# A change to a kernel

A Trainium2 kernel in raw Bass. Each change is traced through the code before it is run; then its result is given, and at the end why.

## The inputs

From the reference program:

~~~python
kernel_name = 'mk_gnn_preln_d2_gnn_r8_67fe4c'
~~~

The reference program's inputs, by name, type and shape:

~~~text
x: float32 [1024, 512]
src: int32 [33792]
dst: int32 [33792]
L0_gnn_Wq: float32 [512, 512]
L0_gnn_bq: float32 [512]
L0_gnn_Wk: float32 [512, 512]
L0_gnn_bk: float32 [512]
L0_gnn_Wv: float32 [512, 512]
L0_gnn_bv: float32 [512]
L1_gnn_alpha: float32 []
L1_gnn_W: float32 [512, 512]
L1_gnn_b: float32 [512]
~~~

## The kernel

This version passes the check below. Parts that the changes do not touch are left out, as marked.

~~~python
import concourse.bass as bass
from concourse import mybir
from contextlib import ExitStack
F32 = mybir.dt.float32
F32R = mybir.dt.float32r
BF16 = mybir.dt.bfloat16
I32 = mybir.dt.int32
I8 = mybir.dt.int8
ALU = mybir.AluOpType
ACT = mybir.ActivationFunctionType
AX = mybir.AxisListType
P = 128
N, D, E = 1024, 512, 33792
NT = N // P
KD = D // P
ET = E // P
HALF = N // 2
NEG = -1.0e6
EPS = 1e-5
SCALE = 1.0 / float(D) ** 0.5
WIN = 24
GRP = 64
NG = N // GRP
TPB = 33
WSTEP, WBACK = 4, 10
EXACT = 4096
BATCH = 4
NB = ET // BATCH
RING = 4
def window(t):
    return min(max(P * (t // TPB) + WSTEP * (t % TPB) - WBACK, 0), N - WIN)
def pieces(t):
    w = window(t)
    return [(g, max(w, GRP * g), min(w + WIN, GRP * g + GRP)) for g in range(w // GRP, (w + WIN - 1) // GRP + 1)]
FIRST = {g: min(t for t in range(ET) if any(p[0] == g for p in pieces(t))) for g in range(NG)}
LAST = {g: max(t for t in range(ET) if any(p[0] == g for p in pieces(t))) for g in range(NG)}
PLAN = [(("Ma", 0), 3, None, 0), (("Ma", 1), 0, None, 2),
        (("M", 0), 1, None, 2), (("M", 1), 1, 0, 1), (("M", 2), 1, 1, 1), (("M", 3), 0, 2, 1),
        (("g", 0), 1, 3, 3), (("G", 0), 1, 4, 2), (("u", 0), 1, 5, 2), (("G", 1), 1, 6, 2), (("G", 2), 0, 7, 2),
        (("G", 3), 0, None, 3), (("G", 4), 0, None, 3), (("G", 5), 0, None, 3), (("G", 6), 0, None, 3),
        (("G", 7), 0, None, 2),
        (("V", 0), 0, None, 4), (("V", 1), 0, None, 4), (("V", 2), 0, None, 5), (("V", 3), 0, None, 4),
        (("V", 4), 0, None, 5), (("V", 5), 0, None, 4), (("V", 6), 0, None, NB), (("V", 7), 0, None, 0)]
LATE = 3
WARM = 36
START = 1
def schedule():
    groups, at, rounds, tiles, degrees, dots = [[("splitw", 0)]], 0, 0, 0, 0, 0
    for step, norms, tile, batches in PLAN:
        group = []
        for _ in range(norms):
            group += [(what, rounds - lag) for lag, what in enumerate(("sum", "squares", "rows")) if 0 <= rounds - lag < NT]
            rounds += 1
        if step == ("M", 1):
            group.append(("gsum", 0))
        if step == ("u", 0):
            group.append(("usum", 0))
        if step in (("G", 2), ("G", 3)):
            group.append(("wv", step[1] - 2))
        if step[0] == "G" and step[1]:
            group += [("c", n) for n in (range(dots, NT) if step[1] == 2 * KD - 1 else (dots,))]
            dots = group[-1][1] + 1
        group.append(step)
        if tile is not None:
            group.append(("T", tile))
            tiles += 1
        if at < min(at + batches, NB):
            group.append(("count", at, min(at + batches, NB)))
            at = group[-1][2]
        if degrees < 2 and tiles == NT and at > LAST[NG // 2 * (degrees + 1) - 1] // BATCH + LATE:
            group.append(("deg", degrees))
            degrees += 1
        groups.append(group)
    assert at == NB and rounds == NT + 2 and dots == NT
    groups.append([("deg", q) for q in range(degrees, 2)])
    return groups
GROUPS = schedule()
STEPS = [s for group in GROUPS for s in group]
VSTEPS = [s for group in GROUPS[:1] for s in group]
VSTEPS += [s for group in GROUPS[1:] for s in sorted(group, key=lambda s: s[0] != "count")]
def kept(a, b):
    return [g for g in range(NG) if a <= LAST[g] // BATCH < b]
PROJ = [s for s in STEPS if s[0] in ("M", "u", "g", "G", "V")]
NPROJ = len(PROJ)
def hi_before(n):
    return sum(s[0] in ("M", "u", "G", "V") for s in PROJ[:n])
def gnn_kernel(nc, x_d, src_d, dst_d, wqT_d, wkT_d, wv_d, wT_d, bq_d, bk_d, bv_d, b_d, alpha_d, out_d):
    with ExitStack() as ctx:
        base = ctx.enter_context(nc.sbuf_tensor("arena", [P, 53150], F32))
        top = nc.sbuf_base
        start = top - 53150 * 4
        at = [start + (-start) % 32]
        def region(nbytes):
            a = at[0]
            at[0] += (nbytes + 31) // 32 * 32
            assert at[0] <= top, (at[0], top)
            return a
        def place(name, shape, dt, offset):
            return nc.alloc_sbuf_tensor_at(name, shape, dt, offset=offset)
        def small(name, shape, dt):
            size = 2 if dt == BF16 else 4
            for s in shape[1:]:
                size *= s
            return place(name, shape, dt, region(size))
        KB = 1024
        r_hT, r_G, r_V, r_A = (region(32 * KB) for _ in range(4))
        r_x, r_W0, r_W2, r_W1, r_R = region(16 * KB), region(16 * KB), region(16 * KB), region(16 * KB), region(8 * KB)
        hT = [place("hT_hi", [P, KD, N], F32R, r_hT), place("hT_lo", [P, KD, N], F32R, r_hT + 16 * KB)]
        agT = [place("agT_hi", [P, KD, N], F32R, r_hT), place("agT_lo", [P, KD, N], F32R, r_hT + 16 * KB)]
        GT = [place("GT_hi", [P, NT, KD, P], F32R, r_G), place("GT_lo", [P, NT, KD, P], F32R, r_G + 16 * KB)]
        h2 = [place("h2_hi", [P, NT, D], F32R, r_G), place("h2_lo", [P, NT, D], F32R, r_G + 16 * KB)]
        wq_raw = place("wq_raw", [P, KD, D], F32, r_G + 24 * KB)
        wk_raw = place("wk_raw", [P, KD, D], F32, r_G + 8 * KB)
        g_terms, u_terms = place("g_terms", [P, KD, D], F32, r_G + 16 * KB), wq_raw
        t_g = g_terms[:, 0, :]
        V = [place("V_hi", [P, NT, D], F32R, r_V), place("V_lo", [P, NT, D], F32R, r_V + 16 * KB)]
        h1 = place("h1", [P, NT, D], F32, r_V)
        wk = [place("wk_hi", [P, KD, D], F32R, r_V + 16 * KB), place("wk_lo", [P, KD, D], F32R, r_V + 24 * KB)]
        o_sb = place("o_sb", [P, NT, D], F32, r_V)
        A = place("A", [P, NT, N], F32R, r_A)
        A_f = A[:, :, :].bitcast(F32)
        A_i = A[:, :, :].bitcast(I32)
        R = place("R", [P, NT, N], I8, r_R)
        bv_sb, u_sb, uh, t_u = (place(n, [P, D], F32, r_R + 2 * KB * i) for i, n in enumerate(("bv_sb", "u_sb", "uh", "t_u")))
        xs = place("xs", [P, NT, D], F32, r_x)
        wq = [place("wq_hi", [P, KD, D], F32R, r_W0), place("wq_lo", [P, KD, D], F32R, r_W0 + 8 * KB)]
        wv = [place("wv_hi", [P, KD, D], F32R, r_W0), place("wv_lo", [P, KD, D], F32R, r_W0 + 8 * KB)]
        wv_raw = place("wv_raw", [P, KD, D], F32, r_W0 + 8 * KB)
        KEY = 1280
# ... lines 130 to 134 left out
        M = [place("M_hi", [P, KD, D], F32R, r_W2), place("M_lo", [P, KD, D], F32R, r_W2 + 8 * KB)]
# ... lines 136 to 165 left out
        bn = small("bn", [P, NT, 6], F32)
        mv = small("mv", [P, NT, 2], F32)
        xsum, xsq, nmean = (small(n, [P, NT], F32) for n in ("xsum", "xsq", "nmean"))
        nhalf = small("nhalf", [P, 1], F32)
        var_e, rstd, nmr = (small(n, [P, 2, NT], F32) for n in ("var_e", "rstd", "nmr"))
# ... lines 171 to 175 left out
        bank = [ctx.enter_context(nc.psum_tensor(f"bank{i}", [P, 512], F32)) for i in range(8)]
        def sem(name):
            return ctx.enter_context(nc.semaphore(name))
        ld_edges, ld_wv, ld_wt = (sem(n) for n in ("ld_edges", "ld_wv", "ld_wt"))
        ld_wq, ld_wk = ([sem(f"{n}{q}") for q in range(2)] for n in ("ld_wq", "ld_wk"))
        ld_x = [sem(f"ld_x{i}") for i in range(4)]
# ... lines 182 to 188 left out
        w_lo = sem("w_lo")
# ... lines 190 to 192 left out
        summed, centred, squared, stats = sem("summed"), sem("centred"), sem("squared"), sem("stats")
        normed, relu = sem("normed"), sem("relu")
        hT_ps, hT_hi, hT_lo = sem("hT_ps"), sem("hT_hi"), sem("hT_lo")
        proj, proj_hi, proj_lo = sem("proj"), sem("proj_hi"), sem("proj_lo")
# ... lines 197 to 210 left out
        def part(T, hl, *ix):
            return T[hl].__getitem__(ix)
        def f(ap):
            return ap.bitcast(F32)
        def bcast(ap, dim, n):
            return ap.unsqueeze(dim).broadcast_to([*ap.shape[:dim], n, *ap.shape[dim:]])
        def proj_index(step):
            return PROJ.index(step)
        block = ctx.enter_context(nc.Block())
        @block.sync
        def _(sp):
            for q in range(2):
                for raw, w_d, loaded in ((wq_raw, wqT_d, ld_wq), (wk_raw, wkT_d, ld_wk)):
                    sp.dma_start(raw[:, 2 * q:2 * q + 2, :],
                                 w_d[2 * q * P:(2 * q + 2) * P, :].rearrange("(k p) n -> p k n", p=P)).then_inc(loaded[q], 16)
# ... lines 226 to 228 left out
            for i in range(4):
                sp.dma_start(xs[:, 2 * i:2 * i + 2, :],
                             x_d[2 * i * P:(2 * i + 2) * P, :].rearrange("(t p) n -> p t n", p=P)).then_inc(ld_x[i], 16)
            sp.dma_start(bv_sb[:, :], bv_d.partition_broadcast(P)).then_inc(ld_bv, 16)
            sp.wait_ge(proj, KD)
            sp.dma_start(wv_raw[:, :, :], wv_d.rearrange("(k p) n -> p k n", p=P)).then_inc(ld_wv, 16)
            sp.wait_ge(proj, NPROJ)
            sp.dma_start(b_sb[:, :], b_d.partition_broadcast(P)).then_inc(ld_b, 16)
            sp.wait_ge(counts_final, 1)
            sp.wait_ge(res_ready, NT)
            sp.dma_start(wt_raw[:, :, :], wT_d.rearrange("(k p) n -> p k n", p=P)).then_inc(ld_wt, 16)
            for n, (j, cols) in enumerate(OUT):
                sp.wait_ge(out_ready, n + 1)
                sp.dma_start(out_d[j * P:(j + 1) * P, cols], o_sb[:, j, cols]).then_inc(stored, 16)
            sp.wait_ge(stored, 16 * len(OUT))
        @block.gpsimd
        def _(pool):
            chain = [0]
            def link(ins):
                chain[0] += 1
                ins.then_inc(pool_chain, 1)
                pool.wait_ge(pool_chain, chain[0])
            def weight_lo(n, hl, raw, q, done):
                ks = slice(2 * q, 2 * q + 2)
                pool.wait_ge(w_hi, n)
                nc.gpsimd.tensor_tensor(hl[1][:, ks, :], raw[:, ks, :], f(hl[0][:, ks, :]), ALU.subtract).then_inc(done, 1)
            nc.gpsimd.memset(f(ones_r[:, :]), 1.0).then_inc(consts, 1)
            nc.gpsimd.iota(iota_i[:, 0:NT * WIN], [[1, NT * WIN]], base=0, channel_multiplier=0).then_inc(consts, 1)
            nc.gpsimd.iota(win_i[:, :], [[P, ET // TPB], [WSTEP, TPB]], base=-WBACK, channel_multiplier=0).then_inc(consts, 1)
            link(nc.gpsimd.memset(ident[:, :], 0.0))
            nc.gpsimd.affine_select(out=ident[:, :], in_=ident[:, :], compare_op=ALU.not_equal, fill=1.0, base=0,
                                    pattern=[[-1, P]], channel_multiplier=1).then_inc(consts, 1)
            nc.gpsimd.memset(nhalf[:, :], -0.5).then_inc(consts, 1)
            link(nc.gpsimd.iota(iotaG[:, :, :].bitcast(I32), [[N, NT], [1, GRP]], base=0, channel_multiplier=0))
            nc.gpsimd.tensor_copy(iotaG[:, :, :], iotaG[:, :, :].bitcast(I32)).then_inc(consts, 1)
            weight_lo(4, wk, wk_raw, 1, wk_lo)
            def tile_sum(out, terms, n, done):
                pool.wait_ge(term, KD * n)
                link(nc.gpsimd.tensor_tensor(terms[:, 0:2, :], terms[:, 0:2, :], terms[:, 2:4, :], ALU.add))
                nc.gpsimd.tensor_tensor(out, terms[:, 0, :], terms[:, 1, :], ALU.add).then_inc(done, 1)
            def minus_mean(t):
                pool.wait_ge(summed, t + 1)
                nc.gpsimd.tensor_scalar(nmean[:, t:t + 1], xsum[:, t:t + 1], -1.0 / D, None, ALU.mult).then_inc(centred, 1)
            def inverse_deviation(layer, t):
                link(nc.gpsimd.tensor_tensor(rstd[:, layer, t:t + 1], var_e[:, layer, t:t + 1], nhalf[:, :], ALU.pow))
            def norm0(t):
                pool.wait_ge(squared, t + 1)
                link(nc.gpsimd.tensor_scalar(var_e[:, 0, t:t + 1], xsq[:, t:t + 1], 1.0 / D, EPS, ALU.mult, ALU.add))
                inverse_deviation(0, t)
                nc.gpsimd.tensor_tensor(nmr[:, 0, t:t + 1], nmean[:, t:t + 1], rstd[:, 0, t:t + 1], ALU.mult).then_inc(normed, 1)
            def norm1(t):
                pool.wait_ge(stats, t + 1)
                link(nc.gpsimd.tensor_scalar(var_e[:, 1, t:t + 1], mv[:, t, 1:2], EPS, None, ALU.add))
                inverse_deviation(1, t)
                nc.gpsimd.tensor_scalar(nmr[:, 1, t:t + 1], mv[:, t, 0:1], rstd[:, 1, t:t + 1], -1.0,
                                        ALU.mult, ALU.mult).then_inc(normed, 1)
            def add_bv(t):
                pool.wait_ge(relu, t + 1)
                nc.gpsimd.tensor_tensor(xs[:, t, :], xs[:, t, :], bv_sb[:, :], ALU.add).then_inc(res_ready, 1)
            pool.wait_ge(consts, 5)
            for step, n, *to in STEPS:
                if step == "sum":
                    minus_mean(n)
                elif step == "squares":
                    norm0(n)
                elif step == "wv":
                    weight_lo(5 + n, wv, wv_raw, n, wv_lo)
                elif step == "gsum":
                    tile_sum(t_g, g_terms, 1, g_sum)
                elif step == "usum":
                    tile_sum(t_u[:, :], u_terms, 2, u_sum)
                elif step == "V":
                    if n == 0:
                        pool.wait_ge(ld_bv, 16)
                    add_bv(n)
                elif step == "count":
                    for g in kept(n, to[0]):
                        pool.wait_ge(count_kept, g + 1)
                        if g == NG // 2:
                            pool.wait_ge(deg_ps, 1)
                        cols = slice(g * GRP, (g + 1) * GRP)
                        link(nc.gpsimd.tensor_tensor(dfold[:, :, :], A_f[:, 0:4, cols], A_f[:, 4:8, cols], ALU.add))
                        link(nc.gpsimd.tensor_tensor(dfold[:, 0:2, :], dfold[:, 0:2, :], dfold[:, 2:4, :], ALU.add))
                        part = slice(g % (NG // 2) * GRP, (g % (NG // 2) + 1) * GRP)
                        nc.gpsimd.tensor_tensor(dpart[:, part], dfold[:, 0, :], dfold[:, 1, :], ALU.add).then_inc(deg_part, 1)
                        pool.wait_ge(deg_part, g + 1)
            pool.wait_ge(ld_b, 32)
            link(nc.gpsimd.tensor_scalar(b_sb[:, :], b_sb[:, :], alpha[:, :], None, ALU.mult))
            def fill(i):
                if i >= 2:
                    pool.wait_ge(pT_ps, 2 * (i - 1))
                else:
                    link(nc.gpsimd.memset(pr[i][:, :], 0.0))
                nc.gpsimd.tensor_scalar(pr[i % 2][:, :], pr[i % 2][:, :], 0.0, negc[:, i:i + 1],
                                        ALU.mult, ALU.add).then_inc(filled, 1)
            pool.wait_ge(c_ready, 1)
            pool.wait_ge(proj, NPROJ)
            fill(0)
            fill(1)
            for i in range(1, NT + 2):
                if i + 1 < NT:
                    fill(i + 1)
                if i >= 2:
                    norm1(i - 2)
                    pool.wait_ge(relu, NT + i - 1)
                    link(nc.gpsimd.tensor_tensor(xs[:, i - 2, :], xs[:, i - 2, :], b_sb[:, :], ALU.add))
                    nc.gpsimd.tensor_tensor(xs[:, i - 2, :], xs[:, i - 2, :], h2f[i % 2][:, :],
                                            ALU.add).then_inc(res2_ready, 1)
        @block.scalar
        def _(act):
            act.dma_start(bqk[:, 0, :], bq_d).then_inc(ld_bqk, 16)
            act.dma_start(bqk[:, 1, :], bk_d).then_inc(ld_bqk, 16)
            act.dma_start(alpha[:, :], alpha_d.partition_broadcast(P)).then_inc(ld_b, 16)
            groups = [0]
            his = [0]
            def norm_relu(layer, t, out):
                act.wait_ge(normed, layer * NT + t + 1)
                nc.scalar.activation(out, xs[:, t, :], ACT.Relu, bias=nmr[:, layer, t:t + 1],
                                     scale=rstd[:, layer, t:t + 1]).then_inc(relu, 1)
            for step, n, *to in STEPS:
                if step == "splitw":
                    for q in range(2):
                        ks = slice(2 * q, 2 * q + 2)
                        act.wait_ge(ld_wq[q], 16)
                        nc.scalar.activation(wq[0][:, ks, :], wq_raw[:, ks, :], ACT.Copy, scale=SCALE).then_inc(w_hi, 1)
                        act.wait_ge(ld_wk[q], 16)
                        nc.scalar.activation(wk[0][:, ks, :], wk_raw[:, ks, :], ACT.Copy).then_inc(w_hi, 1)
                        if q == 0:
                            act.wait_ge(consts, 2)
                            nc.scalar.activation(iotaL[:, :, :], bcast(iota_i[:, 0:P], 2, BATCH), ACT.Copy).then_inc(tables, 1)
                            nc.scalar.activation(iotaW[:, :, :], bcast(iota_i[:, 0:NT * WIN], 2, BATCH), ACT.Copy,
                                                 bias=1.0).then_inc(tables, 1)
                    act.wait_ge(vec_ready, 1)
                    for k in range(KD):
                        nc.scalar.activation(g_terms[:, k, :], wk_raw[:, k, :], ACT.Copy,
                                             scale=bqk_s[:, 0, k:k + 1]).then_inc(term, 1)
                elif step == "usum":
                    act.wait_ge(w_lo, 3)
                    for k in range(KD):
                        nc.scalar.activation(u_terms[:, k, :], wq_raw[:, k, :], ACT.Copy,
                                             scale=bqk_s[:, 1, k:k + 1]).then_inc(term, 1)
                elif step == "sum":
                    if n % 2 == 0:
                        act.wait_ge(ld_x[n // 2], 16)
                    nc.scalar.activation(h1[:, n, :], xs[:, n, :], ACT.Copy, accum_out=xsum[:, n:n + 1]).then_inc(summed, 1)
                elif step == "squares":
                    act.wait_ge(centred, n + 1)
                    nc.scalar.activation(h1[:, n, :], xs[:, n, :], ACT.Square, bias=nmean[:, n:n + 1],
                                         accum_out=xsq[:, n:n + 1]).then_inc(squared, 1)
                elif step == "wv":
                    act.wait_ge(ld_wv, 16)
                    ks = slice(2 * n, 2 * n + 2)
                    nc.scalar.activation(wv[0][:, ks, :], wv_raw[:, ks, :], ACT.Copy).then_inc(w_hi, 1)
                elif step == "rows":
                    norm_relu(0, n, h1[:, n, :])
                elif step == "T":
                    act.wait_ge(hT_ps, n + 1)
                    nc.scalar.activation(hT[0][:, :, n * P:(n + 1) * P],
                                         bank[6 + n % 2][:, :].rearrange("p (k c) -> p k c", k=KD),
                                         ACT.Copy).then_inc(hT_hi, 1)
                elif step == "count":
                    for g in kept(n, to[0]):
                        act.wait_ge(oh_used, LAST[g] // BATCH + 1)
                        nc.scalar.activation(A[:, :, g * GRP:(g + 1) * GRP],
                                             bank[g % 2][:, :].rearrange("p (h d) -> p h d", h=NT),
                                             ACT.Copy).then_inc(count_kept, 1)
                elif step == "deg":
                    act.wait_ge(deg_ps, n + 1)
                    nc.scalar.activation(bank[6 + n][0:1, :], bank[6 + n][0:1, :], ACT.Copy,
                                         accum_out=dsum[0:1, n:n + 1]).then_inc(deg_sum, 1)
                elif step in ("M", "u", "G", "V"):
                    i = proj_index((step, n))
                    ps = bank[2 + i % 4]
                    act.wait_ge(proj, i + 1)
                    if step == "M":
                        nc.scalar.activation(M[0][:, n, :], ps[:, :], ACT.Copy).then_inc(proj_hi, 1)
                    elif step == "u":
                        nc.scalar.activation(u_sb[:, :], ps[:, :], ACT.Copy).then_inc(proj_hi, 1)
                    elif step == "G":
                        half, m = n // KD, n % KD
                        if n == 0:
                            act.wait_ge(proj_lo, proj_index(("g", 0)) + 1)
                        nc.scalar.activation(GT[0][:, 4 * half:4 * half + 4, m, :],
                                             ps[:, :].rearrange("p (t c) -> p t c", t=4),
                                             ACT.Identity, bias=g0[:, m:m + 1]).then_inc(proj_hi, 1)
                    else:
                        if n == 0:
                            act.wait_ge(c_ready, 1)
                        nc.scalar.activation(V[0][:, n, :], ps[:, :], ACT.Copy).then_inc(proj_hi, 1)
            for i in range(NT + 2):
                if 1 <= i <= NT:
                    j = i - 1
                    if j >= 2:
                        act.wait_ge(attended, j - 1)
                    for q in range(2):
                        act.wait_ge(pT_ps, 2 * j + q + 1)
                        nc.scalar.activation(pT[j % 2][0][:, 4 * q:4 * q + 4, :],
                                             bank[q][:, :].rearrange("p (b c) -> p b c", b=4),
                                             ACT.Copy).then_inc(pT_hi, 1)
                if i < NT:
                    act.wait_ge(maxed, i + 1)
                    nc.scalar.activation(pr[i % 2][:, :], pr[i % 2][:, :], ACT.Exp, bias=negmax[:, i:i + 1],
                                         accum_out=rowsum[:, i:i + 1]).then_inc(expd, 1)
                if i == 3:
                    act.wait_ge(ld_wt, 16)
                    nc.scalar.activation(wt[0][:, :, :], wt_raw[:, :, :], ACT.Copy).then_inc(w_hi, 1)
                if i >= 2:
                    j = i - 2
                    if j >= 2:
                        act.wait_ge(h2_lo, j - 1)
                        act.wait_ge(res2_ready, j - 1)
                    norm_relu(1, j, h2f[j % 2][:, :])
                    act.wait_ge(relu, NT + j + 1)
                    nc.scalar.activation(h2[0][:, j, :], h2f[j % 2][:, :], ACT.Copy).then_inc(h2_hi, 1)
            for n in range(2 * KD):
                half, m = n // KD, n % KD
                act.wait_ge(agg_ps, n + 1)
                nc.scalar.activation(agT[0][:, m, half * HALF:(half + 1) * HALF], bank[AGG_BANK[n]][:, :],
                                     ACT.Copy).then_inc(agg_hi, 1)
        @block.vector
        def _(dve):
            chain = [0]
            def link(ins):
                chain[0] += 1
                ins.then_inc(dve_chain, 1)
                dve.wait_ge(dve_chain, chain[0])
            def edge_keys():
                dve.wait_ge(ld_edges, 32)
                nc.vector.tensor_scalar(key_i[0][:, :], src_i[:, :], P - 1, None, ALU.bitwise_and)
                nc.vector.tensor_scalar(key_i[1][:, :], src_i[:, :], N - P, None, ALU.bitwise_and)
                dve.wait_ge(consts, 3)
                link(nc.vector.tensor_scalar(win0[:, :], win_i[:, :], 0.0, float(N - WIN), ALU.max, ALU.min))
                link(nc.vector.tensor_tensor(key_t[0][:, :], dst_i[:, :], win0[:, :], ALU.subtract))
                nc.vector.tensor_copy(lo_b[:, :], key_i[0][:, :])
                nc.vector.scalar_tensor_tensor(out=key_t[1][:, :], in0=key_i[1][:, :], scalar=float(WIN) / P,
                                               in1=key_t[0][:, :], op0=ALU.mult, op1=ALU.add)
                link(nc.vector.tensor_scalar(key_t[2][:, :], key_t[0][:, :], float(WIN), None, ALU.is_lt))
                link(nc.vector.scalar_tensor_tensor(out=key_t[3][:, :], in0=key_t[0][:, :], scalar=0.0,
                                                    in1=key_t[2][:, :], op0=ALU.is_ge, op1=ALU.mult))
                link(nc.vector.scalar_tensor_tensor(out=key_b[:, :], in0=key_t[1][:, :], scalar=1.0,
                                                    in1=key_t[3][:, :], op0=ALU.add, op1=ALU.mult))
                dve.wait_ge(tables, 2)
            def one_hots(a, b):
                for q in range(a, b):
                    if q >= RING:
                        dve.wait_ge(oh_used, q - RING + 1)
                    tiles = slice(BATCH * q, BATCH * q + BATCH)
                    nc.vector.tensor_tensor(ohL[:, q % RING, :, :], iotaL[:, :, :], bcast(lo_b[:, tiles], 1, P), ALU.is_equal)
                    nc.vector.tensor_tensor(ohW[:, q % RING, :, :, :].rearrange("p h d b -> p (h d) b"), iotaW[:, :, :],
                                            bcast(key_b[:, tiles], 1, NT * WIN), ALU.is_equal).then_inc(oh_ready, 1)
            def row_stats(t):
                link(nc.vector.bn_stats(bn[:, t, :], xs[:, t, :]))
                nc.vector.bn_aggr(mv[:, t, :], bn[:, t, :]).then_inc(stats, 1)
            def split_lo(n, hl, raw, ks=slice(0, KD), scale=1.0):
                dve.wait_ge(w_hi, n)
                nc.vector.scalar_tensor_tensor(out=hl[1][:, ks, :], in0=raw[:, ks, :], scalar=scale, in1=f(hl[0][:, ks, :]),
                                               op0=ALU.mult, op1=ALU.subtract).then_inc(w_lo, 1)
            for step, n, *to in VSTEPS:
                if step == "splitw":
                    split_lo(1, wq, wq_raw, slice(0, 2), SCALE)
                    split_lo(2, wk, wk_raw, slice(0, 2))
                    edge_keys()
                    dve.wait_ge(ld_bqk, 32)
                    link(nc.vector.tensor_scalar(bqk_s[:, :, :], bqk[:, :, :], SCALE, None, ALU.mult))
                    nc.vector.tensor_tensor(bprod[:, :], bqk_s[:, 0, :], bqk[:, 1, :], ALU.mult).then_inc(vec_ready, 1)
                    one_hots(0, START)
                    split_lo(3, wq, wq_raw, slice(2, 4), SCALE)
                elif step == "count":
                    one_hots(max(n, START), to[0])
                elif step in ("sum", "squares", "rows", "Ma", "gsum", "usum", "wv"):
                    pass
                elif step == "deg":
                    dve.wait_ge(deg_sum, n + 1)
                    nc.vector.tensor_reduce(dmax[0:1, n:n + 1], bank[6 + n][0:1, :], AX.X, ALU.max).then_inc(deg_max, 1)
                elif step == "T":
                    dve.wait_ge(hT_hi, n + 1)
                    hi = hT[0][:, :, n * P:(n + 1) * P]
                    nc.vector.tensor_tensor(hT[1][:, :, n * P:(n + 1) * P],
                                            bank[6 + n % 2][:, :].rearrange("p (k c) -> p k c", k=KD), f(hi),
                                            ALU.subtract).then_inc(hT_lo, 1)
                elif step == "g":
                    i = proj_index((step, n))
                    dve.wait_ge(proj, i + 1)
                    nc.vector.tensor_copy(g0[:, :], bank[2 + i % 4][:, 0:KD]).then_inc(proj_lo, 1)
                elif step == "u":
                    i = proj_index((step, n))
                    dve.wait_ge(proj_hi, hi_before(i + 1))
                    nc.vector.memset(dbad[:, :], 0.0).then_inc(proj_lo, 1)
                elif step == "c":
                    dve.wait_ge(relu, n + 1)
                    dve.wait_ge(proj_hi, hi_before(proj_index(("u", 0)) + 1))
                    link(nc.vector.tensor_tensor_reduce(out=uh[:, :], in0=h1[:, n, :], in1=u_sb[:, :], scale=1.0,
                                                        scalar=0.0, op0=ALU.mult, op1=ALU.add, accum_out=c_f[:, n:n + 1]))
                    if n == NT - 1:
                        dve.wait_ge(bb_kept, 1)
                        link(nc.vector.tensor_scalar(negc[:, :], c_f[:, :], bb[:, :], None, ALU.add))
                        nc.vector.tensor_scalar(negc[:, :], negc[:, :], -1.0, NEG, ALU.mult, ALU.add).then_inc(c_ready, 1)
                else:
                    i = proj_index((step, n))
                    ps = bank[2 + i % 4]
                    dve.wait_ge(proj_hi, hi_before(i + 1))
                    if (step, n) == ("M", 0):
                        dve.wait_ge(bb_ps, 1)
                        nc.vector.tensor_reduce(bb[:, :], bank[7][:, 0:KD], AX.X, ALU.add).then_inc(bb_kept, 1)
                    if step == "M":
                        ins = nc.vector.tensor_tensor(M[1][:, n, :], ps[:, :], f(M[0][:, n, :]), ALU.subtract)
                    elif step == "G":
                        half, m = n // KD, n % KD
                        ins = nc.vector.scalar_tensor_tensor(
                            out=GT[1][:, 4 * half:4 * half + 4, m, :], in0=ps[:, :].rearrange("p (t c) -> p t c", t=4),
                            scalar=g0[:, m:m + 1], in1=f(GT[0][:, 4 * half:4 * half + 4, m, :]),
                            op0=ALU.add, op1=ALU.subtract)
                    else:
                        ins = nc.vector.tensor_tensor(V[1][:, n, :], ps[:, :], f(V[0][:, n, :]), ALU.subtract)
                    ins.then_inc(proj_lo, 1)
            dve.wait_ge(deg_max, 2)
            nc.vector.tensor_scalar(dbad[0:1, 0:1], dsum[0:1, 0:1], dsum[0:1, 1:2], float(E), ALU.add, ALU.not_equal)
            link(nc.vector.tensor_scalar(dbad[0:1, 1:2], dmax[0:1, 0:1], dmax[0:1, 1:2], float(EXACT), ALU.max, ALU.is_ge))
            nc.vector.tensor_tensor(flag[0:1, :], dbad[0:1, 0:1], dbad[0:1, 1:2], ALU.add).then_inc(flag_ready, 1)
            dve.wait_ge(flag_ready, 1)
            general = nc.vector.value_load(flag[0:1, 0:1], min_val=0, max_val=2)
            with dve.If(general > 0):
                dve.wait_ge(res_ready, NT)
                nc.vector.tensor_scalar(gen_key[:, :].bitcast(I32), src_i[:, :], P - 1, None, ALU.bitwise_and).then_inc(gen_prep, 1)
                dve.wait_ge(gen_prep, 1)
                nc.vector.tensor_copy(gen_lo[:, :], gen_key[:, :].bitcast(I32)).then_inc(gen_prep, 1)
                dve.wait_ge(gen_prep, 2)
                nc.vector.memset(gen0[:, :], 0.0)
                nc.vector.tensor_scalar(gen_i[:, :], src_i[:, :], N - P, None, ALU.bitwise_and).then_inc(gen_prep, 1)
                dve.wait_ge(gen_prep, 3)
                nc.vector.scalar_tensor_tensor(out=gen_key[:, :], in0=gen_i[:, :], scalar=float(N) / P, in1=dst_i[:, :],
                                               op0=ALU.mult, op1=ALU.add).then_inc(gen_prep, 1)
                nc.vector.memset(dbad[:, :], 0.0).then_inc(gen_R_s, 1)
                dve.wait_ge(gen_prep, 4)
                dve.wait_ge(consts, 6)
                with dve.Fori(0, NG) as g:
                    with dve.Fori(0, (ET // 2)) as q:
# ... lines 566 to 571 left out
                        last.then_inc(gen_ready, 1)
                    nc.vector.tensor_scalar(iotaG[:, :, :], iotaG[:, :, :], float(GRP), None, ALU.add).then_inc(gen_iota, 1)
                    dve.wait_ge(gen_ps, g + 1)
                    got = bank[0][:, :].rearrange("p (h d) -> p h d", h=NT)
# ... lines 576 to 587 left out
            def degree_columns():
                for j in range(NT):
                    ins = nc.vector.tensor_tensor_reduce(
                        out=diag_d[:, :], in0=bank[6 + j // 4][:, j % 4 * P:(j % 4 + 1) * P], in1=ident[:, :], scale=1.0,
                        scalar=0.0, op0=ALU.mult, op1=ALU.add, accum_out=deg[:, j:j + 1])
                    if j < NT - 1:
                        link(ins)
                ins.then_inc(deg_kept, 1)
                dve.wait_ge(deg_kept, 1)
                link(nc.vector.tensor_scalar(deg[:, :], deg[:, :], 1.0, None, ALU.max))
                nc.vector.reciprocal(rdeg[:, :], deg[:, :]).then_inc(rdeg_ready, 1)
            degree_columns()
            def h2_lo_part(j):
                dve.wait_ge(h2_hi, j + 1)
                nc.vector.tensor_tensor(h2[1][:, j, :], h2f[j % 2][:, :], f(h2[0][:, j, :]), ALU.subtract).then_inc(h2_lo, 1)
            for i in range(NT + 2):
# ... lines 604 to 612 left out
                if i == 3:
                    dve.wait_ge(ld_b, 32)
                    dve.wait_ge(rdeg_ready, 1)
                    nc.vector.tensor_scalar(rdeg[:, :], rdeg[:, :], alpha[:, :], None, ALU.mult).then_inc(rdeg_ready, 1)
                    dve.wait_ge(ld_wt, 16)
                    split_lo(7, wt, wt_raw)
# ... lines 619 to 627 left out
                if i >= 2:
# ... lines 629 to 632 left out
                    nc.vector.scalar_tensor_tensor(out=xs[:, j, :], in0=bank[6 + j % 2][:, :], scalar=rinv[:, j:j + 1],
                                                   in1=xs[:, j, :], op0=ALU.mult, op1=ALU.add).then_inc(x2_ready, 1)
                    dve.wait_ge(x2_ready, j + 1)
                    row_stats(j)
# ... lines 637 to 653 left out
            for n, (j, cols) in enumerate(OUT):
                dve.wait_ge(res2_ready, j + 1)
                dve.wait_ge(out_ps, n + 1)
                nc.vector.scalar_tensor_tensor(out=o_sb[:, j, cols], in0=bank[OUT_BANK[n]][:, cols], scalar=rdeg[:, j:j + 1],
                                               in1=xs[:, j, cols], op0=ALU.mult, op1=ALU.add).then_inc(out_ready, 1)
        @block.tensor
        def _(pe):
# ... lines 661 to 664 left out
            def product(out, lhs, rhs, pairs, first, final):
                for k, (a, b) in enumerate(pairs):
                    mm(out, lhs[0][a], rhs[0][b], start=(first and k == 0), stop=False)
                    mm(out, lhs[0][a], rhs[1][b], start=False, stop=False)
                    last = mm(out, lhs[1][a], rhs[0][b], start=False, stop=(final and k == len(pairs) - 1))
                return last
            def three_pass(out, lhs, rhs, pairs):
                return product(out, lhs, rhs, pairs, True, True)
            def count(a, b):
                for q in range(a, b):
# ... lines 675 to 684 left out
                    last.then_inc(oh_used, 1)
            def degrees(rows, q, first, stop):
                for n, row in enumerate(rows):
                    last = mm(bank[6 + q][:, :], ones_r[:, :], row, start=(first and n == 0),
                              stop=stop and n == len(rows) - 1, skip_group_check=True)
                return last
            every = slice(None)
            def cols(k, m, width=P):
                return (every, k, slice(m * width, (m + 1) * width))
            for step, n, *to in STEPS:
# ... lines 695 to 708 left out
                elif step == "deg":
                    pe.wait_ge(deg_part, NG // 2 * (n + 1))
                    pe.wait_ge(hT_lo, NT)
                    degrees([dpart[:, :]], n, True, True).then_inc(deg_ps, 1)
                elif step == "Ma":
                    pe.wait_ge(w_lo, 2)
                    for m in (2 * n, 2 * n + 1):
                        product(bank[2 + m][:, :], wq, wk, [(cols(k, m), cols(k, 0, D)) for k in (0, 1)], True, False)
                elif step in ("M", "u", "g", "G", "V"):
# ... lines 718 to 721 left out
                    if step == "M":
                        pe.wait_ge(w_lo, 3)
                        pe.wait_ge(wk_lo, 1)
                        if n == 0:
# ... lines 726 to 741 left out
                    else:
                        if n == 0:
                            pe.wait_ge(wv_lo, 2)
                        last = three_pass(ps[:, :], hT, wv, [(cols(k, n), cols(k, 0, D)) for k in range(KD)])
                    last.then_inc(proj, 1)
            def scores(i):
                for q in range(2):
                    if i < 2:
                        pe.wait_ge(proj_lo, max(n + 1 for n in range(NPROJ) if n % 4 == 2 * i + q))
                    else:
                        pe.wait_ge(masked, 2 * (i - 2) + q + 1)
                    three_pass(bank[2 + (2 * i + q) % 4][:, :], GT, hT,
                               [((every, i, k, every), cols(k, q, HALF)) for k in range(KD)]).then_inc(scored, 1)
# ... lines 755 to 758 left out
            with pe.If(general > 0):
# ... lines 760 to 775 left out
                for h in range(NT):
# ... lines 777 to 779 left out
                    last.then_inc(gen_deg, 1)
            def aggregate(rows, groups):
                for h in rows:
                    if groups[0] == 0:
# ... lines 784 to 836 left out
            aggregate(range(NT - 2, NT), range(KD, 2 * KD))
            pe.wait_ge(w_lo, 4)
            for n, (j, part) in enumerate(OUT):
                if n % 4 == 0 and j < NT:
# ... lines 841 to 845 left out
OUT = [(j, slice(0, D)) for j in range(NT - 1)] + [(NT - 1, slice(0, D // 2)), (NT - 1, slice(D // 2, D))]
OUT_BANK = [2 + n % 4 for n in range(NT)] + [0]
AGG_BANK = [2, 3, 4, 5, 0, 1, 6, 7]
def kernel(**inputs):
# ... lines 850 to 853 left out
    def columns(v):
        return _np.asarray(v).reshape(-1, P).T
# ... lines 856 to 866 left out
    for name, a in layout.items():
        a = _np.ascontiguousarray(a)
        arrays[f"in_{name}"] = a
        args.append(nc.dram_tensor(f"in_{name}", a.shape, _mybir.dt.from_np(a.dtype), kind="ExternalInput").ap())
    out = nc.dram_tensor("out_dram", (N, D), _mybir.dt.float32, kind="ExternalOutput").ap()
# ... lines 872 to 875 left out
~~~

## The check

Each version is built for the chip and then run in the instruction-level simulator with its race detector on. The run must end, and the outputs must be finite and agree with the reference within bounds. A version can fail by a data race, a semaphore race, a deadlock, NaN or inf, wrong values, a read of memory that it has not written, or a refusal by the build. The simulator fills memory that was never written with NaN and refuses most reads of bytes that still belong to an earlier tile.

## Change 1, to the kernel above

~~~diff
--- before.py
+++ after.py
@@ -34,32 +34,32 @@
     return [(g, max(w, GRP * g), min(w + WIN, GRP * g + GRP)) for g in range(w // GRP, (w + WIN - 1) // GRP + 1)]
 FIRST = {g: min(t for t in range(ET) if any(p[0] == g for p in pieces(t))) for g in range(NG)}
 LAST = {g: max(t for t in range(ET) if any(p[0] == g for p in pieces(t))) for g in range(NG)}
-PLAN = [(("Ma", 0), 3, None, 0), (("Ma", 1), 0, None, 2),
-        (("M", 0), 1, None, 2), (("M", 1), 1, 0, 1), (("M", 2), 1, 1, 1), (("M", 3), 0, 2, 1),
-        (("g", 0), 1, 3, 3), (("G", 0), 1, 4, 2), (("u", 0), 1, 5, 2), (("G", 1), 1, 6, 2), (("G", 2), 0, 7, 2),
-        (("G", 3), 0, None, 3), (("G", 4), 0, None, 3), (("G", 5), 0, None, 3), (("G", 6), 0, None, 3),
-        (("G", 7), 0, None, 2),
-        (("V", 0), 0, None, 4), (("V", 1), 0, None, 4), (("V", 2), 0, None, 5), (("V", 3), 0, None, 4),
-        (("V", 4), 0, None, 5), (("V", 5), 0, None, 4), (("V", 6), 0, None, NB), (("V", 7), 0, None, 0)]
+PLAN = [(("Ma", 0), ["stats 0", "stats 1"], None, 0),
+        (("Ma", 1), ["stats 2", "stats 3", "rows 0"], None, 2),
+        (("M", 0), ["rows 1"], 0, 2),
+        (("M", 1), ["rows 2"], 1, 2),
+        (("M", 2), ["rows 3"], 2, 1),
+        (("M", 3), ["gsum 0"], 3, 2),
+        (("G", 0), ["sum 4", "sum 5", "squares 4"], None, 2),
+        (("g", 0), [], None, 1),
+        (("G", 1), ["sum 6", "squares 5", "rows 4"], 4, 3),
+        (("G", 2), ["sum 7", "squares 6", "rows 5"], 5, 3),
+        (("G", 3), ["squares 7", "rows 6", "usum 0"], 6, 3),
+        (("G", 4), ["rows 7", "wv 0"], 7, 3),
+        (("u", 0), [], None, 0),
+        (("G", 5), ["c 0", "c 1", "wv 1"], None, 2),
+        (("G", 6), ["c 2", "c 3", "c 4"], None, 1),
+        (("G", 7), ["c 5", "c 6", "c 7"], None, 2),
+        (("V", 0), [], None, 4), (("V", 1), [], None, 4), (("V", 2), [], None, 5), (("V", 3), [], None, 4),
+        (("V", 4), [], None, 5), (("V", 5), [], None, 4), (("V", 6), [], None, 66), (("V", 7), [], None, 0)]
+STATS0 = sum(s.startswith("stats") for _, others, _, _ in PLAN for s in others)
 LATE = 3
 WARM = 36
 START = 1
 def schedule():
-    groups, at, rounds, tiles, degrees, dots = [[("splitw", 0)]], 0, 0, 0, 0, 0
-    for step, norms, tile, batches in PLAN:
-        group = []
-        for _ in range(norms):
-            group += [(what, rounds - lag) for lag, what in enumerate(("sum", "squares", "rows")) if 0 <= rounds - lag < NT]
-            rounds += 1
-        if step == ("M", 1):
-            group.append(("gsum", 0))
-        if step == ("u", 0):
-            group.append(("usum", 0))
-        if step in (("G", 2), ("G", 3)):
-            group.append(("wv", step[1] - 2))
-        if step[0] == "G" and step[1]:
-            group += [("c", n) for n in (range(dots, NT) if step[1] == 2 * KD - 1 else (dots,))]
-            dots = group[-1][1] + 1
+    groups, at, tiles, degrees = [[("splitw", 0)]], 0, 0, 0
+    for step, others, tile, batches in PLAN:
+        group = [(what, int(n)) for what, n in (s.split() for s in others)]
         group.append(step)
         if tile is not None:
             group.append(("T", tile))
@@ -71,7 +71,7 @@
             group.append(("deg", degrees))
             degrees += 1
         groups.append(group)
-    assert at == NB and rounds == NT + 2 and dots == NT
+    assert at == NB and tiles == NT
     groups.append([("deg", q) for q in range(degrees, 2)])
     return groups
 GROUPS = schedule()
@@ -111,7 +111,8 @@
         h2 = [place("h2_hi", [P, NT, D], F32R, r_G), place("h2_lo", [P, NT, D], F32R, r_G + 16 * KB)]
         wq_raw = place("wq_raw", [P, KD, D], F32, r_G + 24 * KB)
         wk_raw = place("wk_raw", [P, KD, D], F32, r_G + 8 * KB)
-        g_terms, u_terms = place("g_terms", [P, KD, D], F32, r_G + 16 * KB), wq_raw
+        g_terms = place("g_terms", [P, KD, D], F32, r_G + 16 * KB)
+        u_terms = place("u_terms", [P, KD, D], F32, r_V + 24 * KB)
         t_g = g_terms[:, 0, :]
         V = [place("V_hi", [P, NT, D], F32R, r_V), place("V_lo", [P, NT, D], F32R, r_V + 16 * KB)]
         h1 = place("h1", [P, NT, D], F32, r_V)
@@ -267,27 +268,29 @@
                 link(nc.gpsimd.tensor_tensor(terms[:, 0:2, :], terms[:, 0:2, :], terms[:, 2:4, :], ALU.add))
                 nc.gpsimd.tensor_tensor(out, terms[:, 0, :], terms[:, 1, :], ALU.add).then_inc(done, 1)
             def minus_mean(t):
-                pool.wait_ge(summed, t + 1)
+                pool.wait_ge(summed, t + 1 - STATS0)
                 nc.gpsimd.tensor_scalar(nmean[:, t:t + 1], xsum[:, t:t + 1], -1.0 / D, None, ALU.mult).then_inc(centred, 1)
             def inverse_deviation(layer, t):
                 link(nc.gpsimd.tensor_tensor(rstd[:, layer, t:t + 1], var_e[:, layer, t:t + 1], nhalf[:, :], ALU.pow))
             def norm0(t):
-                pool.wait_ge(squared, t + 1)
+                pool.wait_ge(squared, t + 1 - STATS0)
                 link(nc.gpsimd.tensor_scalar(var_e[:, 0, t:t + 1], xsq[:, t:t + 1], 1.0 / D, EPS, ALU.mult, ALU.add))
                 inverse_deviation(0, t)
                 nc.gpsimd.tensor_tensor(nmr[:, 0, t:t + 1], nmean[:, t:t + 1], rstd[:, 0, t:t + 1], ALU.mult).then_inc(normed, 1)
-            def norm1(t):
-                pool.wait_ge(stats, t + 1)
-                link(nc.gpsimd.tensor_scalar(var_e[:, 1, t:t + 1], mv[:, t, 1:2], EPS, None, ALU.add))
-                inverse_deviation(1, t)
-                nc.gpsimd.tensor_scalar(nmr[:, 1, t:t + 1], mv[:, t, 0:1], rstd[:, 1, t:t + 1], -1.0,
+            def norm1(layer, t):
+                pool.wait_ge(stats, layer * STATS0 + t + 1)
+                link(nc.gpsimd.tensor_scalar(var_e[:, layer, t:t + 1], mv[:, t, 1:2], EPS, None, ALU.add))
+                inverse_deviation(layer, t)
+                nc.gpsimd.tensor_scalar(nmr[:, layer, t:t + 1], mv[:, t, 0:1], rstd[:, layer, t:t + 1], -1.0,
                                         ALU.mult, ALU.mult).then_inc(normed, 1)
             def add_bv(t):
                 pool.wait_ge(relu, t + 1)
                 nc.gpsimd.tensor_tensor(xs[:, t, :], xs[:, t, :], bv_sb[:, :], ALU.add).then_inc(res_ready, 1)
             pool.wait_ge(consts, 5)
             for step, n, *to in STEPS:
-                if step == "sum":
+                if step == "stats":
+                    norm1(0, n)
+                elif step == "sum":
                     minus_mean(n)
                 elif step == "squares":
                     norm0(n)
@@ -329,7 +332,7 @@
                 if i + 1 < NT:
                     fill(i + 1)
                 if i >= 2:
-                    norm1(i - 2)
+                    norm1(1, i - 2)
                     pool.wait_ge(relu, NT + i - 1)
                     link(nc.gpsimd.tensor_tensor(xs[:, i - 2, :], xs[:, i - 2, :], b_sb[:, :], ALU.add))
                     nc.gpsimd.tensor_tensor(xs[:, i - 2, :], xs[:, i - 2, :], h2f[i % 2][:, :],
@@ -358,12 +361,13 @@
                             nc.scalar.activation(iotaL[:, :, :], bcast(iota_i[:, 0:P], 2, BATCH), ACT.Copy).then_inc(tables, 1)
                             nc.scalar.activation(iotaW[:, :, :], bcast(iota_i[:, 0:NT * WIN], 2, BATCH), ACT.Copy,
                                                  bias=1.0).then_inc(tables, 1)
+                elif step == "gsum":
                     act.wait_ge(vec_ready, 1)
                     for k in range(KD):
                         nc.scalar.activation(g_terms[:, k, :], wk_raw[:, k, :], ACT.Copy,
                                              scale=bqk_s[:, 0, k:k + 1]).then_inc(term, 1)
                 elif step == "usum":
-                    act.wait_ge(w_lo, 3)
+                    act.wait_ge(proj, KD)
                     for k in range(KD):
                         nc.scalar.activation(u_terms[:, k, :], wq_raw[:, k, :], ACT.Copy,
                                              scale=bqk_s[:, 1, k:k + 1]).then_inc(term, 1)
@@ -372,7 +376,7 @@
                         act.wait_ge(ld_x[n // 2], 16)
                     nc.scalar.activation(h1[:, n, :], xs[:, n, :], ACT.Copy, accum_out=xsum[:, n:n + 1]).then_inc(summed, 1)
                 elif step == "squares":
-                    act.wait_ge(centred, n + 1)
+                    act.wait_ge(centred, n + 1 - STATS0)
                     nc.scalar.activation(h1[:, n, :], xs[:, n, :], ACT.Square, bias=nmean[:, n:n + 1],
                                          accum_out=xsq[:, n:n + 1]).then_inc(squared, 1)
                 elif step == "wv":
@@ -479,6 +483,10 @@
             def row_stats(t):
                 link(nc.vector.bn_stats(bn[:, t, :], xs[:, t, :]))
                 nc.vector.bn_aggr(mv[:, t, :], bn[:, t, :]).then_inc(stats, 1)
+            def stats0(t):
+                if t % 2 == 0:
+                    dve.wait_ge(ld_x[t // 2], 16)
+                row_stats(t)
             def split_lo(n, hl, raw, ks=slice(0, KD), scale=1.0):
                 dve.wait_ge(w_hi, n)
                 nc.vector.scalar_tensor_tensor(out=hl[1][:, ks, :], in0=raw[:, ks, :], scalar=scale, in1=f(hl[0][:, ks, :]),
@@ -497,6 +505,8 @@
                     one_hots(max(n, START), to[0])
                 elif step in ("sum", "squares", "rows", "Ma", "gsum", "usum", "wv"):
                     pass
+                elif step == "stats":
+                    stats0(n)
                 elif step == "deg":
                     dve.wait_ge(deg_sum, n + 1)
                     nc.vector.tensor_reduce(dmax[0:1, n:n + 1], bank[6 + n][0:1, :], AX.X, ALU.max).then_inc(deg_max, 1)
~~~

### Trace

1. Hunks in order.
 - `PLAN`/`schedule()`: the side steps are listed by hand. Tiles 0–3 get "stats", tiles 4–7 keep "sum"/"squares", `("G", 0)` now precedes `("g", 0)`, and `("u", 0)` follows `("G", 4)`. `STATS0` is new.
 - The assert becomes `at == NB and tiles == NT`.
 - `u_terms` moves from `wq_raw` to r_V+24 KB.
 - Pool: `minus_mean`/`norm0` subtract STATS0, `norm1` takes a layer, and there is a "stats" branch (`summed`, `squared`, `stats`, `normed`).
 - Scalar: the `g_terms` writes move into "gsum", "usum" waits on `proj`, and "squares" subtracts STATS0.
 - Vector: `stats0(t)` and a "stats" branch that waits on `ld_x`.

2. Does the schedule build? Batches before V: 2+2+2+1+2+2+1+3+3+3+3+0+2+1+2 = 29. Then V0–V5 give 33, 37, 42, 46, 51, 55, and V6 is capped at 66. NB = 264/4 = 66. The tiles column names 0–7 once each, so tiles = 8. STATS0 counts "stats 0" to "stats 3" = 4. Both assert terms hold.

3. Do the new counts of the layer-0 statistics match? Vector makes `stats` 1..4 for tiles 0..3, and Pool's `norm1(0, t)` waits for `0*4 + t + 1` = 1..4. For tile 4 Scalar's sum makes `summed` 1 and Pool waits for 4+1−4 = 1; `centred` 1 meets Scalar's wait 4+1−4 = 1; `squared` 1 meets Pool's wait of 1. For tile 7 every count is 4. `normed` rises in tile order, because Pool meets stats 0–3 and then squares 4–7, so `norm_relu(0, t)` waiting for t+1 is right. Layer 1 waits for `stats` 4+t+1, first 5, last 12. The counts agree.

4. Are the bytes of xs, bn and mv written before they are read? `stats0` waits `ld_x[0]` at t=0 and `ld_x[1]` at t=2, and each load covers two tiles. `row_stats` links bn_stats to bn_aggr through `dve_chain`. Scalar's read of xs for rows 0 follows `normed`, which follows `stats`, which follows the load. Nothing is open here.

5. Who else owns the bytes of `u_terms`? It covers r_V+24..32 KB, which is `wk_lo` and the upper half of `V_lo`. The last printed users of `wk_lo` are the M products. PROJ starts M0..M3, so `act.wait_ge(proj, KD)` = 4 means all four are complete. V_lo follows a V product, which PE issues after u. PE's wait for `u_sum` is in lines left out. `g_terms` at r_G+16 KB is still written before Pool's `term` wait of 4 at "gsum", and "usum" makes `term` 8, the second wait. No conflict shows in the printed lines.

6. PROJ after the change, by index: M0 0, M1 1, M2 2, M3 3, G0 4, g 5, G1 6, G2 7, G3 8, G4 9, u 10, then G5 11. Does the swap of G0 and g agree with the unchanged waits? Scalar at G0 has
 `if n == 0: act.wait_ge(proj_lo, proj_index(("g", 0)) + 1)`,
 which is now `proj_lo >= 6`. After it comes the activation with `bias=g0[:, m:m + 1]` and `.then_inc(proj_hi, 1)`.

7. Who can raise `proj_lo` to 6? The printed increments are all on Vector: the M/G/V remainder (`ins.then_inc(proj_lo, 1)`), g's `tensor_copy` into `g0`, and u's memset. Vector walks VSTEPS, where only "count" is moved forward inside a group, so G0's group still precedes g's group. M0..M3 give `proj_lo` = 4. Then Vector reaches G0, with i = 4, and executes `dve.wait_ge(proj_hi, hi_before(i + 1))`. `hi_before(5)` counts M0, M1, M2, M3 and G0 = 5.

8. Who can raise `proj_hi` to 5? Only Scalar, in its M, u, G and V branches. The four M copies give 4, and the fifth is the G0 activation, which sits behind `proj_lo >= 6`. So Scalar holds G0 until `proj_lo` is 6, while Vector holds at `proj_lo` = 4 until `proj_hi` is 5. The fifth and sixth `proj_lo` increments (G0's remainder and g's copy) both lie after Vector's wait. The Trainium skill says that the Vector and Scalar queues are strict FIFO, so g's copy cannot pass G0's instruction. The cycle closes.

9. Could another unit break the cycle? PE can finish the G0 and g products, but those only raise `proj`. Pool raises neither semaphore in its printed code. The vector lines left out lie inside or after the `general` block, behind the stuck step. The old order put g at index 4 and G0 at index 5: `proj_lo >= 5` was then met by M0..M3 and g before Vector reached G0.

10. Is the point reached without an earlier stop? Vector's one-hots up to G0's group go to q = 10, which needs `oh_used >= 7`; PE's count(6, 7) stands in group M2. Scalar's "gsum" in M3 waits `vec_ready`, which Vector raises in "splitw". At G0, Scalar's "squares 4" waits `centred` 1, which Pool gives after `summed` 1. PE's count and transpose bodies are left out, but the orders around them are consistent. The printed operations before G0 show no unordered pair: the new stats accesses are closed in step 4, and `u_terms` comes later.

11. Weighing: the circular wait between Scalar's G0 and Vector's G0 exists on every schedule and needs no timing. The remaining new accesses closed, or depend on unseen lines that come later. The forecast is that the run stops with Scalar waiting on `proj_lo` and Vector on `proj_hi`.

Verdict before the run: it deadlocks (chance of passing: 2 in 100).

### Result

The version deadlocked.

~~~text
DeadlockException: Deadlock detected!
simulate(): machine quiescent with 71 timeline(s) still parked — deadlock:
  core 0 I-168: parked on SemWait { wait: SyncWait { sync_type: semaphore, id: 139, ant_name: Some("proj"), wait_mode: sem_ge_imm, wait_value: Some(22), wait_reg: None }, receive_overhead_ns: 0 }
  core 0 I-1723: parked on SemWait { wait: SyncWait { sync_type: semaphore, id: 119, ant_name: Some("oh_ready"), wait_mode: sem_ge_imm, wait_value: Some(12), wait_reg: None }, receive_overhead_ns: 29 }
~~~

## Trying a fix

Steps 7 and 8 hold. Of 71 waits two are printed: `proj` 22 is NPROJ; `oh_ready` 12 is the batch in g's group, behind Vector's stuck G0. g must precede G0. Likewise `("G", 4)` needs hT tiles 4 to 7, yet tile 7 follows it; u can carry that tile.

~~~diff
--- before.py
+++ after.py
@@ -41,11 +41,11 @@
         (("M", 2), ["rows 3"], 2, 1),
         (("M", 3), ["gsum 0"], 3, 2),
-        (("G", 0), ["sum 4", "sum 5", "squares 4"], None, 2),
-        (("g", 0), [], None, 1),
+        (("g", 0), ["sum 4", "sum 5", "squares 4"], None, 2),
+        (("G", 0), [], None, 1),
         (("G", 1), ["sum 6", "squares 5", "rows 4"], 4, 3),
         (("G", 2), ["sum 7", "squares 6", "rows 5"], 5, 3),
         (("G", 3), ["squares 7", "rows 6", "usum 0"], 6, 3),
-        (("G", 4), ["rows 7", "wv 0"], 7, 3),
-        (("u", 0), [], None, 0),
+        (("u", 0), ["rows 7", "wv 0"], 7, 3),
+        (("G", 4), [], None, 0),
         (("G", 5), ["c 0", "c 1", "wv 1"], None, 2),
         (("G", 6), ["c 2", "c 3", "c 4"], None, 1),
~~~

M0 to M3 and g raise `proj_lo` to 5, which is Scalar's new bound at G0, so the cycle opens. Tile 7 now precedes G4, and `usum` still precedes u. Batches stay 29 before V and tiles stay 8. The second swap shifts u to index 9 and G4 to 10; every printed count follows `PROJ`. The risk is a left-out wait in the tensor code that the new order of side steps upsets. Chance of passing: 85 in 100.

The patched version passed the check.

The run confirms that the two swaps together pass; the patched version was not run on a chip. Putting g before G0 cures the circular wait. It gives up G0 ahead of g, and G4 ahead of u. Neither swap ran alone, so the second is unproven: "`("G", 4)` needs hT tiles 4 to 7" is a guess, because the G operands and PE's waits are in left-out lines.

## Why change 1 failed

Two engines that each run in order must not each wait, before their own increment, for one that the other makes only after its own wait. The code's order decides the case, together with the Trainium skill's statement that the Vector and Scalar queues are strict FIFO. Before the change g stood ahead of G0 in `PLAN`, so Vector had made g's copy before it met G0. A chip would hang too, since both semaphores would stop at 4; not run.

The trace in hindsight. The forecast was right, and for the right cause. Steps 6 to 8 decided it, and they hold. Step 5 on `u_terms` and step 10 on PE rest partly on left-out lines. Step 2 counted the tiles as eight but did not ask where tile 7 stands against `("G", 4)`, and no later step asked it; whether that order alone would fail was not run. The patched version keeps the new statistics and the `STATS0` arithmetic of steps 3 and 4, which the check accepted.

To carry over. When a list that drives several in-order engines is reordered, recompute each wait taken from a list position, such as `proj_index(("g", 0)) + 1`, and check that the increments it counts do not stand behind a wait of the incrementing engine that only work after the recomputed wait can meet. A wait that work ahead of the recomputed wait meets, such as Vector's `proj_hi` waits at M0 to M3, does no harm.
